# A change to a kernel

A Trainium2 kernel in raw Bass. Each change is traced through the code before it is run; then its result is given, and at the end why.

## The inputs

The reference program's inputs, by name, type and shape:

~~~text
x: float32 [64, 64, 256]
ctx_2048: float32 [64, 64, 256]
L0_xattn_Wn: float32 [64, 64]
L0_xattn_bn: float32 [64]
L0_xattn_Wm: float32 [64, 64]
L0_xattn_bm: float32 [64]
L0_xattn_Wl: float32 [64, 64]
L0_xattn_bl: float32 [64]
L0_xattn_Wo: float32 [64, 64]
L0_xattn_bo: float32 [64]
L1_xattn_ln1_scale: float32 [256]
L1_xattn_ln1_offset: float32 [256]
L1_xattn_wq1: float32 [256, 2048]
L1_xattn_bq1: float32 [2048]
L1_xattn_wk1: float32 [256, 2048]
L1_xattn_bk1: float32 [2048]
L1_xattn_wv1: float32 [256, 2048]
L1_xattn_bv1: float32 [2048]
L1_xattn_wo1: float32 [2048, 256]
L1_xattn_bo1: float32 [256]
L1_xattn_bias_k1: float32 [1, 1, 16, 128]
L1_xattn_bias_v1: float32 [1, 1, 16, 128]
L1_xattn_ln2_scale: float32 [256]
L1_xattn_ln2_offset: float32 [256]
L1_xattn_wq2: float32 [256, 2048]
L1_xattn_bq2: float32 [2048]
L1_xattn_wk2: float32 [256, 2048]
L1_xattn_bk2: float32 [2048]
L1_xattn_wv2: float32 [256, 2048]
L1_xattn_bv2: float32 [2048]
L1_xattn_wo2: float32 [2048, 256]
L1_xattn_bo2: float32 [256]
L1_xattn_bias_k2: float32 [1, 1, 16, 128]
L1_xattn_bias_v2: float32 [1, 1, 16, 128]
L1_xattn_ln_mlp_scale: float32 [256]
L1_xattn_ln_mlp_offset: float32 [256]
L1_xattn_w_fc1: float32 [256, 1024]
L1_xattn_b_fc1: float32 [1024]
L1_xattn_w_fc2: float32 [1024, 256]
L1_xattn_b_fc2: float32 [256]
~~~

## The kernel

This version passes the check below. Parts that the changes do not touch are left out, as marked.

~~~python
import concourse.bass as bass
from concourse import mybir
F32 = mybir.dt.float32
F32R = mybir.dt.float32r
ACT = mybir.ActivationFunctionType
ALU = mybir.AluOpType
AX = mybir.AxisListType
P = 128
BATCH, Q, D = 64, 64, 256
H, K, F = 16, 128, 1024
LAYERS = 2
TOK = 512
BLOCKS = BATCH * Q // TOK
PAIRS = TOK // P
DC = D // P
HG = 4
GROUPS = H // HG
SLOTS = GROUPS * PAIRS
KEYS = Q + 1
FT = F // P
EPS = 1e-5
SCALE = float(K) ** -0.5
ZPAIRS = BATCH // 2
ZX, ZS = 8, 4
ZAHEAD = 6
def projections(slot, last):
    if slot < 12:
        uses = ([("Q", slot + 4, 0)], [("K", slot + 4, 0)], [("V", slot + 3, 0)])
    elif slot == 12:
        uses = ([("X", 0, 1)], [("X", 1, 1)], [("V", 15, 0), ("X", 2, 1)])
    elif slot == 13:
        uses = ([("Q", 0, 1)], [("X", 3, 1), ("Q", 1, 1)], [("K", 0, 1), ("V", 0, 1)])
    elif slot == 14:
        uses = ([("K", 1, 1)], [("Q", 2, 1), ("K", 2, 1)], [("V", 1, 1)])
    else:
        uses = ([("Q", 3, 1)], [("K", 3, 1)], [("V", 2, 1)])
    if last and slot >= 11:
        uses = {11: ([("Q", 15, 0)], [("K", 15, 0)], []),
                12: ([("X", 0, 1)], [("X", 1, 1)], [("V", 14, 0)]),
                13: ([], [("V", 15, 0)], [("X", 2, 1)]),
                14: ([], [("X", 3, 1)], [])}.get(slot, ([], [], []))
    return uses
FIRST_X = [("X", n, 0) for n in range(4)]
EARLY = {SLOTS: ("Q", 0, 1), SLOTS + 1: ("Q", 1, 1)}
PROLOGUE = [("K", 0, 0), ("Q", 2, 0), ("V", 0, 0), ("K", 1, 0), ("Q", 3, 0), ("K", 2, 0),
            ("V", 1, 0), ("K", 3, 0), ("V", 2, 0)]
TOP_SPLITS = [("k", 0), ("v", 0)]
PROLOGUE_SPLITS = {("V", 0, 0): ("k", 1), ("V", 1, 0): ("v", 1), ("V", 2, 0): ("k", 2)}
SLOT_SPLITS = {0: [("o", 0)], 1: [("v", 2)], 2: [("o", 1)], 3: [("k", 3)], 5: [("v", 3)], 6: [("o", 2)], 7: [("o", 3)]}
Q_SPLIT_SLOT = 13
SPARSE = 13
def bank_plan(uses, first_bank, before):
    seq = list(before)
    plan = {}
    for n, use in enumerate(uses):
        plan[use] = ((first_bank + n) % 2, seq[-2] if len(seq) > 1 else None)
        seq.append(use)
    return plan
def block_plan(last):
    uses = [u for s in range(SLOTS) for part in projections(s, last) for u in part]
    return bank_plan(uses + (list(EARLY.values()) if last else []), len(PROLOGUE) % 2, PROLOGUE[-2:])
def first_block_plan():
    return bank_plan(FIRST_X + [("Q", 0, 0), ("Q", 1, 0)] + PROLOGUE, 0, [])
def split_now(slot, first, last):
    if first:
        return SLOT_SPLITS.get(slot, [])
    return [("q", slot - Q_SPLIT_SLOT)] if last and slot >= Q_SPLIT_SLOT else []
def ge(engine, sem, value):
    if isinstance(value, int) and value <= 0:
        return
    engine.wait_ge(sem, value)
def ge_apart(engine, sem, value, apart):
    engine.wait_ge(sem, value)
    engine.sem_inc(apart, 1)
class Space:
    def __init__(self, nc, at):
        self.nc, self.at = nc, at
    def put(self, name, shape, dtype=F32, at=None):
        size = 4
        for n in shape[1:]:
            size *= n
        if at is None:
            at = self.at
            self.at += (size + 31) // 32 * 32
        t = self.nc.alloc_sbuf_tensor_at(name, shape, dtype, offset=at)
        t_at = at
        return t, t_at
def build(nc, x, ctx, zw, zb, weights, rows, ln, bo, b2, out):
    base = (nc.sbuf_base + 31) // 32 * 32
    sp = Space(nc, base)
    w_hi, w_lo, w_raw, w_at = {}, {}, {}, {}
    PIECE = DC * HG * K
    for n in "qkvo":
        w_hi[n], w_at[n] = sp.put("w_hi_" + n, [P, GROUPS, PIECE], F32R)
        w_lo[n], lo_at = sp.put("w_lo_" + n, [P, GROUPS, PIECE], F32R)
        w_raw[n], _ = sp.put("w_raw_" + n, [P, GROUPS, PIECE], F32, lo_at)
    q_sb, shared_at = sp.put("q_sb", [P, 2, HG, TOK])
    k_sb, _ = sp.put("k_sb", [P, 2, HG, 2 * PAIRS, KEYS])
    v_sb, v_at = sp.put("v_sb", [P, PAIRS, HG * K])
    rows_sb, _ = sp.put("rows_sb", [P, K], F32, v_at + 2 * HG * K * 4)
    h_hi, _ = sp.put("h_hi", [P, DC, TOK], F32R)
    h_lo, _ = sp.put("h_lo", [P, DC, TOK], F32R)
    c_hi, _ = sp.put("c_hi", [P, DC, TOK], F32R)
    c_lo, shared_end = sp.put("c_lo", [P, DC, TOK], F32R)
    shared_end += DC * TOK * 4
    x_st, _ = sp.put("x_st", [P, PAIRS, D])
    kv_st, _ = sp.put("kv_st", [P, PAIRS, D])
    ln_bc, _ = sp.put("ln_bc", [P, 2, D])
# ... lines 109 to 148 left out
    assert zs.at <= v_at + 2 * HG * K * 4
    g_hi, _ = sp.put("g_hi", [P, FT, TOK], F32R, w_at["k"])
    g_lo, _ = sp.put("g_lo", [P, FT, TOK], F32R, w_at["k"] + 16384)
    g_raw, _ = sp.put("g_raw", [P, 4, TOK], F32, w_at["v"])
    b2_bc, _ = sp.put("b2_bc", [P, D], F32, w_at["v"] + 8192)
    ps_pr = [nc.alloc_psum_tensor(f"ps_pr{i}", [P, 512], F32) for i in range(2)]
    ps_l = nc.alloc_psum_tensor("ps_l", [P, 2, 512], F32)
    ps_t = nc.alloc_psum_tensor("ps_t", [P, 512], F32)
    ps_c = nc.alloc_psum_tensor("ps_c", [P, 512], F32)
    ps_o = [nc.alloc_psum_tensor(f"ps_o{i}", [P, 512], F32) for i in range(2)]
    scr = nc.dram_tensor("x_scratch", (3 * BLOCKS, TOK, D), F32, kind="Internal").ap()
# ... lines 160 to 164 left out
    q_mm k_mm v_mm x_mm q_ev k_ev v_ev x_hi_ev x_ev bias_col qk_done max_done sub_done exp_done sum_done rec_done norm_done
    t_done pt_ev pv_done cxhi_done cxlo_done o_done pbt_done pbt_ev fin_done xout_done
    m_bld m_xld m_rld m_sto m_st m_mv m_eps m_rs m_xn m_aff m_xh m_x m_xhi m_xlo
    m_fc1 m_gelu m_ghi m_glo m_fc2 m_res m_out""".split()
    S = type("Semaphores", (), {n: nc.alloc_semaphore(n) for n in names})
    z_ld = [S.z_ld0, S.z_ld1, S.z_ld2, S.z_ld3]
# ... lines 171 to 181 left out
    def evac_of(use, gb):
        kind, idx, nxt = use
        sem = {"Q": S.q_ev, "K": S.k_ev, "V": S.v_ev, "X": S.x_ev}[kind]
        return sem, (gb + nxt) * (4 if kind == "X" else SLOTS) + idx + 1
    with nc.Block() as block:
        @block.sync
        def _(e):
            def load_piece(n, group, stage):
                src = weights[4 * stage + "qkvo".index(n)].rearrange("p (g c) -> p g c", g=GROUPS)
                e.dma_start(w_raw[n][:, group, :], src[:, group, :]).then_inc(w_ld[n], 16)
            def load_w(n, stage):
                for group in range(GROUPS):
                    load_piece(n, group, stage)
            def load_rows(stage):
                e.dma_start(rows_sb[0:5 * H, :], rows[stage]).then_inc(S.rows_ld, 16)
            def load_ln(stage):
                e.dma_start(ln_bc[:], ln[stage].partition_broadcast(P)).then_inc(S.lnb_ld, 16)
            def load_bo(layer):
                e.dma_start(bw_sb[H + 1:H + 2, :], bo[layer:layer + 1, :]).then_inc(S.bo_ld, 16)
            def z_load(i, r):
                e.dma_start(z_x[:, r % ZX, :], xp[i]).then_inc(z_ld[r % ZS], 16)
                e.dma_start(z_s[:, r % ZS, :], cp[i]).then_inc(z_ld[r % ZS], 16)
            def z_store(i, r):
                e.wait_ge(S.z_outd, i + 1)
                e.dma_start(sp_pairs[i], z_o[:, r % 2, :]).then_inc(z_so[r % 2], 16)
# ... lines 207 to 239 left out
            def store_out(gb):
                e.wait_ge(S.xout_done, gb + 1)
                e.dma_start(tok(scr[gb + BLOCKS]), x_st[:]).then_inc(S.x_st_ok, 16)
            def sp_block(gb, very_first, next_context):
                if very_first:
                    e.wait_ge(S.x_mm, 2)
                else:
                    store_out(gb - 1)
                    e.wait_ge(S.x_st_ok, gb * 16)
                e.dma_start(x_st[:], tok(scr[gb + 1])).then_inc(S.x_ld, 16)
                e.wait_ge(S.x_mm, gb * 4 + 4)
                e.dma_start(kv_st[:], tok(cb[next_context])).then_inc(S.kv_ld, 16)
                e.wait_ge(S.x_mm, gb * 4 + 6)
                e.dma_start(x_st[:], tok(scr[gb])).then_inc(S.res_ld, 16)
            for layer in range(LAYERS):
# ... lines 255 to 268 left out
                if layer + 1 < LAYERS:
                    load_w("v", layer + 1)
                else:
                    e.dma_start(b2_bc[:], b2.partition_broadcast(P)).then_inc(S.m_bld, 16)
                e.wait_ge(S.pv_done, gl * SLOTS + (SLOTS - 1))
# ... lines 274 to 280 left out
            def m_load(b):
                e.dma_start(kv_st[:], tok(scr[b + m0])).then_inc(S.m_xld, 16)
# ... lines 283 to 287 left out
            def m_store(b):
                e.wait_ge(S.m_out, b * 2 + 2)
                e.dma_start(tok(ob[b]), x_st[:]).then_inc(S.m_sto, 16)
                e.wait_ge(S.m_sto, b * 16 + 16)
            def m_residual(b):
                m_store(b - 1)
                e.dma_start(x_st[:], tok(scr[b + m0])).then_inc(S.m_rld, 16)
# ... lines 295 to 301 left out
        def _(e):
# ... lines 303 to 312 left out
            def z_normalise(i, r):
                k, par = r % ZS, r % 2
                ge_apart(e, S.z_mvd, i + 1, S.apart_pool)
                e.tensor_scalar(z_rs[:, par, :], z_mv[:, par, :, 1], EPS, None, ALU.add).then_inc(S.z_eps, 1)
                e.wait_ge(S.z_eps, i + 1)
                e.tensor_tensor(z_rs[:, par, :], z_rs[:, par, :], mhalf[:, 0:2], ALU.pow).then_inc(S.z_rsd, 1)
                ge_apart(e, S.z_rsd, i + 1, S.apart_pool)
                if not (isinstance(i, int) and i == 0):
                    ge_apart(e, S.z_s1, i, S.apart_pool)
                e.tensor_scalar(z_sn[:], z_s[:, k, :], z_mv[:, par, 1, 0:1], z_rs[:, par, 1:2], ALU.subtract, ALU.mult).then_inc(S.z_norm_s, 1)
            def rstd_of(n):
                ge_apart(e, S.mv_done, n, S.apart_pool)
                e.tensor_scalar(rstd[:], mv[:, :, 1], EPS, None, ALU.add).then_inc(S.eps_done, 1)
                e.wait_ge(S.eps_done, n)
                e.tensor_tensor(rstd[:], rstd[:], mhalf[:], ALU.pow).then_inc(S.rs_done, 1)
            def affine(n):
                e.wait_ge(S.xn_done, n)
                e.tensor_tensor(x_st[:], x_st[:], ln_bc[:, 0:1, :].to_broadcast([P, PAIRS, D]), ALU.mult).then_inc(S.aff_done, 1)
                e.wait_ge(S.aff_done, n)
                e.tensor_tensor(x_st[:], x_st[:], ln_bc[:, 1:2, :].to_broadcast([P, PAIRS, D]), ALU.add).then_inc(S.xh_done, 1)
            def bias_columns(hg):
                par = hg % 2
                e.tensor_copy(k_sb[:, par, :, :, Q], bkey_c[:, HG * hg:HG * hg + HG].unsqueeze(2)
                              .to_broadcast([P, HG, 2 * PAIRS])).then_inc(S.bias_col, 1)
            def split_low(n, group, stage):
                e.wait_ge(w_hi_ok[n], stage * GROUPS + (group + 1))
                if group:
                    e.wait_ge(w_ok[n], stage * GROUPS + group)
                if n == "o" and group == 0:
                    e.wait_ge(S.bw_mm, stage + 1)
                e.tensor_tensor(w_lo[n][:, group, :], w_raw[n][:, group, :], w_hi[n][:, group, :].bitcast(F32), ALU.subtract).then_inc(w_ok[n], 1)
            def pool_block(gb, first, last, layer):
                def splits(slots):
                    for s in slots:
                        for n, group in split_now(s, first, last):
                            split_low(n, group, layer + 1 if last else layer)
                for hg in (1, 2):
                    if not (first and hg == 1):
                        ge_apart(e, S.qk_done, gb * SLOTS + PAIRS * (hg - 1), S.apart_pool)
                    bias_columns(hg)
                    splits(range(0, 5) if hg == 1 else range(5, 8))
                rstd_of(gb + 2)
                ge_apart(e, S.qk_done, gb * SLOTS + PAIRS * 2, S.apart_pool)
                bias_columns(3)
                if last:
                    e.wait_ge(S.lnb_ld, layer * 16 + 32)
                affine(gb + 2)
                if not last:
                    ge_apart(e, S.qk_done, gb * SLOTS + PAIRS * 3, S.apart_pool)
                    bias_columns(0)
# ... lines 363 to 383 left out
            def m_norm(n):
                ge_apart(e, S.m_mv, n, S.apart_pool)
                e.tensor_scalar(rstd[:], mv[:, :, 1], EPS, None, ALU.add).then_inc(S.m_eps, 1)
                e.wait_ge(S.m_eps, n)
                e.tensor_tensor(rstd[:], rstd[:], mhalf[:], ALU.pow).then_inc(S.m_rs, 1)
                e.wait_ge(S.m_xn, n)
                e.tensor_tensor(kv_st[:], kv_st[:], ln_bc[:, 0:1, :].to_broadcast([P, PAIRS, D]), ALU.mult).then_inc(S.m_aff, 1)
                e.wait_ge(S.m_aff, n)
                e.tensor_tensor(kv_st[:], kv_st[:], ln_bc[:, 1:2, :].to_broadcast([P, PAIRS, D]), ALU.add).then_inc(S.m_xh, 1)
            def m_residual(n):
                e.wait_ge(S.m_rld, n * 16)
                e.tensor_tensor(x_st[:], x_st[:], b2_bc[:].unsqueeze(1).to_broadcast([P, PAIRS, D]), ALU.add).then_inc(S.m_res, 1)
# ... lines 396 to 401 left out
        def _(e):
            def z_exp(i, par, b):
                e.wait_ge(S.z_nmx_ok, i * 2 + (b + 1))
                for tc in range(2):
                    ins = e.activation(z_p[:, par, b, tc, :], ps_l[:, b, 256 * tc:256 * tc + 256], ACT.Exp,
                                       bias=z_nmx[:, b, tc:tc + 1], accum_out=z_sum[:, b, tc:tc + 1])
                ins.then_inc(S.z_exp, 1)
            def z_ptev(i):
                e.wait_ge(S.z_t, i * 2 + 2)
                e.activation(z_pt[:, 1].rearrange("p a t -> p (a t)"), ps_c[:], ACT.Copy).then_inc(S.z_pt_ev1, 1)
            def z_evac_m(i):
                e.wait_ge(S.z_s1, i + 1)
                for b in range(2):
                    r = slice(64 * b, 64 * b + 64)
                    e.activation(z_mn[r, b, :], ps_pr[0][r, 0:256], ACT.Identity, bias=z_b[r, 0:1])
                e.activation(z_mm[:], ps_pr[0][:, 256:512], ACT.Identity, bias=z_b[:, 1:2]).then_inc(S.z_m_ev, 1)
            def z_evac_v(i, k, first=False):
                e.wait_ge(S.z_vmm, i + 1)
                if not first:
                    e.wait_ge(S.z_pv, i - 1)
                e.activation(z_v[:, k].rearrange("p a b -> p (a b)"), ps_pr[1][:, 0:256], ACT.Copy).then_inc(S.z_v_ev, 1)
            e.wait_ge(S.z_wt_mm, 1)
            e.activation(z_wt[:].rearrange("p a b -> p (a b)"), ps_pr[0][:], ACT.Copy).then_inc(S.z_wt_ev, 1)
            e.wait_ge(S.z_wl_mm, 1)
            e.activation(z_wt[:, 2, :], ps_pr[1][:, 0:128], ACT.Copy).then_inc(S.z_wl_ev, 1)
            e.activation(z_c[:], ps_pr[1][:, 128:129], ACT.Identity, bias=z_b[:, 3:4]).then_inc(S.z_bias, 1)
            e.wait_ge(S.consts_ok, 7)
            z_evac_m(0)
            z_evac_v(0, 0, True)
            plans = {last: block_plan(last) for last in (False, True)}
            first_plan = first_block_plan()
            def split_high(n, group, stage):
                if group == 0:
                    e.wait_ge(w_ld[n], (stage + 1) * 16 * GROUPS)
                e.activation(w_hi[n][:, group, :], w_raw[n][:, group, :], ACT.Copy).then_inc(w_hi_ok[n], 1)
            def evac(use, bank, gb):
                kind, idx, nxt = use
# ... lines 439 to 447 left out
                elif kind == "X":
                    dst = h_hi if idx < 2 else c_hi
                    t = 256 * (idx % 2)
                    e.wait_ge(S.x_mm, n * 4 + (idx + 1))
                    e.activation(dst[:, :, t:t + 256], ps_pr[bank][:].rearrange("p (c t) -> p c t", c=DC), ACT.Copy).then_inc(S.x_hi_ev, 1)
            def z_step(i, r, prev, nxt):
                z_exp(i, r % 2, 0)
                if prev:
                    z_ptev(i - 1)
                if nxt:
                    z_evac_m(i + 1)
                z_exp(i, r % 2, 1)
                if nxt:
                    z_evac_v(i + 1, (r + 1) % 2, r == 0)
# ... lines 462 to 474 left out
            def act_slot(gb, s, first, last, layer, plan, uses, work=True):
                B = gb * SLOTS
                def exponentials():
                    if work:
                        e.wait_ge(S.sub_done, B + (s + 1))
                        e.activation(s_sb[:], s_sb[:], ACT.Exp, scale=SCALE).then_inc(S.exp_done, 1)
                sparse = last and s >= SPARSE
                if not sparse:
                    exponentials()
                    for u in uses[0]:
                        evac(u, plan[u][0], gb)
                if not (first and s == 0):
                    e.wait_ge(S.t_done, B + s)
                    if not (first and s == 1):
                        e.wait_ge(S.pv_done, B + (s - 1))
                    e.activation(pt_sb[:], ps_t[:], ACT.Copy).then_inc(S.pt_ev, 1)
                if sparse:
                    exponentials()
                if not (first and s == 0):
                    if s in (0, SLOTS):
                        nb = gb if s == 0 else gb + 1
                        e.wait_ge(S.pbt_done, nb)
                        e.activation(pbt_sb[0:H + 2, :], ps_c[0:H + 2, :], ACT.Copy).then_inc(S.pbt_ev, 1)
                for u in uses[1]:
                    evac(u, plan[u][0], gb)
                if not (first and s == 0):
                    e.wait_ge(S.pv_done, B + s)
                    if not (first and s == 1):
                        e.wait_ge(S.o_done, B + (s - 1))
                    e.activation(cx_hi[:], ps_c[:], ACT.Copy).then_inc(S.cxhi_done, 1)
                for u in uses[2]:
                    evac(u, plan[u][0], gb)
                for n, group in split_now(s, first, last):
                    split_high(n, group, layer + 1 if last else layer)
            def act_block(gb, first, last, layer):
                for s in range(SLOTS):
                    act_slot(gb, s, first, last, layer, plans[last], projections(s, last))
            with e.Fori(0, LAYERS) as layer:
                g0 = layer * BLOCKS
                for n, group in TOP_SPLITS:
                    split_high(n, group, layer)
                e.wait_ge(S.prm_ok, layer + 1)
                for u in [("Q", 0, 0), ("Q", 1, 0)] + PROLOGUE:
                    evac(u, first_plan[u][0], g0)
                    if u in PROLOGUE_SPLITS:
                        split_high(*PROLOGUE_SPLITS[u], layer)
                act_block(g0, True, False, layer)
                with e.Fori(1, BLOCKS - 1) as b:
                    act_block(b + g0, False, False, layer)
                act_block(g0 + (BLOCKS - 1), False, True, layer)
                act_slot(g0 + (BLOCKS - 1), SLOTS, False, True, layer, None, [[], [], []], work=False)
            def m_xhi(b, i):
                e.wait_ge(S.m_x, b * 2 + (i - 1))
                e.activation(h_hi[:, :, 256 * i:256 * i + 256], ps_pr[i][:].rearrange("p (c t) -> p c t", c=DC), ACT.Copy).then_inc(S.m_xhi, 1)
            def m_gelu(b, first):
                for j in range(FT):
                    if first and j < 2:
                        e.wait_ge(S.q_mm, LAYERS * BLOCKS * SLOTS + (j + 1))
                    else:
                        e.wait_ge(S.m_fc1, b * FT + (j - 1))
                    if not (first and j < 4):
                        e.wait_ge(S.m_glo, b * FT + (j - 3))
                    e.activation(g_raw[:, j % 4, :], ps_pr[j % 2][:], ACT.Gelu, bias=prm[:, j:j + 1]).then_inc(S.m_gelu, 1)
            e.wait_ge(S.prm_ok, LAYERS + 1)
            m_gelu(0, True)
            with e.Fori(1, BLOCKS) as b:
                m_xhi(b, 0)
                m_xhi(b, 1)
                m_gelu(b, False)
        @block.vector
        def _(e):
            for half in range(2):
                e.memset(z_w[64 * half:64 * half + 64, :, 64 * (1 - half):64 * (1 - half) + 64], 0.0).then_inc(S.z_zero, 1)
            def z_stats(g, r):
                i, k, par = g * ZX + r, r % ZX, r % 2
                e.wait_ge(z_ld[r % ZS], g * (ZX // ZS * 32) + (r // ZS + 1) * 32)
                ge(e, S.z_mvd, i)
                e.bn_stats(z_st6[:, 0, :], z_x[:, k, :])
                e.bn_stats(z_st6[:, 1, :], z_s[:, r % ZS, :]).then_inc(S.z_st, 1)
                ge_apart(e, S.z_st, i + 1, S.apart_dve)
                e.bn_aggr(z_mv[:, par, 0, :], z_st6[:, 0, :])
                e.bn_aggr(z_mv[:, par, 1, :], z_st6[:, 1, :]).then_inc(S.z_mvd, 1)
            def z_normalise(g, r):
                i, k, par = g * ZX + r, r % ZX, r % 2
                e.wait_ge(S.z_rsd, i + 1)
                ge(e, S.z_s1, i)
                e.tensor_scalar(z_xn[:], z_x[:, k, :], z_mv[:, par, 0, 0:1], z_rs[:, par, 0:1], ALU.subtract, ALU.mult).then_inc(S.z_norm_x, 1)
            def z_max(i, b):
                e.wait_ge(S.z_l, i * 2 + (b + 1))
                e.reduce_max(z_nmx[:, b, :], ps_l[:, b, :].rearrange("p (a s) -> p a s", a=2), AX.X, negate=True).then_inc(S.z_nmx_ok, 1)
            def z_probs(i, par, b):
                e.wait_ge(S.z_exp, i * 2 + (b + 1))
                e.reciprocal(z_rc[:, b, :], z_sum[:, b, :]).then_inc(S.z_rec, 1)
                e.wait_ge(S.z_rec, i * 2 + (b + 1))
                for tc in range(2):
                    ins = e.tensor_scalar(z_p[:, par, b, tc, :], z_p[:, par, b, tc, :], z_rc[:, b, tc:tc + 1], None, ALU.mult)
                ins.then_inc(S.z_normd, 1)
            def z_ptev(i):
                e.wait_ge(S.z_t, i * 2 + 1)
                e.tensor_copy(z_pt[:, 0].rearrange("p a t -> p (a t)"), ps_t[:]).then_inc(S.z_pt_ev0, 1)
            def z_final(g, r):
                i, k = g * ZX + r, r % ZX
                e.wait_ge(S.z_pv, i + 1)
                ge(e, z_so[k % 2], (g * (ZX // 2) + r // 2) * 16)
                e.scalar_tensor_tensor(out=z_o[:, k % 2, :], in0=ps_o[0][:, 0:256], scalar=z_c[:, 0:1], in1=z_x[:, k, :],
                                       op0=ALU.add, op1=ALU.add).then_inc(S.z_outd, 1)
            plans = {last: block_plan(last) for last in (False, True)}
            first_plan = first_block_plan()
            def evac(use, bank, gb):
                kind, idx, nxt = use
                n = gb + nxt
                if kind == "V":
                    e.wait_ge(S.v_mm, n * SLOTS + (idx + 1))
                    e.tensor_copy(v_sb[:, idx % PAIRS, :], ps_pr[bank][:]).then_inc(S.v_ev, 1)
                elif kind == "X":
                    hi, lo = (h_hi, h_lo) if idx < 2 else (c_hi, c_lo)
                    t = 256 * (idx % 2)
                    e.wait_ge(S.x_hi_ev, n * 4 + (idx + 1))
                    e.tensor_tensor(lo[:, :, t:t + 256], ps_pr[bank][:].rearrange("p (c t) -> p c t", c=DC),
                                    hi[:, :, t:t + 256].bitcast(F32), ALU.subtract).then_inc(S.x_ev, 1)
            def ln_stats(gb, p):
                if p == 0:
                    e.wait_ge(S.x_ld, gb * 16 + 16)
                ins = e.bn_stats(st6[:, p, :], x_st[:, p, :])
                if p == PAIRS - 1:
                    ins.then_inc(S.st_done, 1)
            def ln_mean(gb):
                ge_apart(e, S.st_done, gb + 1, S.apart_dve)
                for p in range(PAIRS):
                    ins = e.bn_aggr(mv[:, p, :], st6[:, p, :])
                ins.then_inc(S.mv_done, 1)
            def ln_normalise(gb):
                e.wait_ge(S.rs_done, gb + 1)
                for p in range(PAIRS):
                    ins = e.tensor_scalar(x_st[:, p, :], x_st[:, p, :], mv[:, p, 0:1], rstd[:, p:p + 1], ALU.subtract, ALU.mult)
                ins.then_inc(S.xn_done, 1)
            def parameters(stage):
                e.wait_ge(S.rows_t, stage + 1)
                e.tensor_copy(prm[:], ps_t[:, 0:5 * H]).then_inc(S.prm_ok, 1)
            def split_low(n, group, stage):
                e.wait_ge(w_hi_ok[n], stage * GROUPS + (group + 1))
                e.tensor_tensor(w_lo[n][:, group, :], w_raw[n][:, group, :], w_hi[n][:, group, :].bitcast(F32), ALU.subtract).then_inc(w_ok[n], 1)
# ... lines 617 to 657 left out
            def x_out(gb):
                e.wait_ge(S.fin_done, gb + 1)
                e.wait_ge(S.res_ld, gb * 16 + 16)
                for i in range(2):
                    dst = x_st[:, 2 * i:2 * i + 2, :].rearrange("p a d -> p (a d)")
                    ins = e.tensor_tensor(dst, ps_o[i][:], dst, ALU.add)
                ins.then_inc(S.xout_done, 1)
            def logits(b):
                r = slice(64 * b, 64 * b + 64)
                return ps_l[r, :, 0:4 * KEYS].rearrange("p a (h c) -> p a h c", h=2)[:, :, :, KEYS * b:KEYS * b + KEYS]
            def dve_slot(gb, s, first, last, layer, plan, uses, work=True):
                B = gb * SLOTS
# ... lines 670 to 699 left out
                for u in uses[0] + uses[1]:
                    evac(u, plan[u][0], gb)
                if not (first and s == 0):
                    e.wait_ge(S.cxhi_done, B + s)
                    e.tensor_tensor(cx_lo[:], ps_c[:], cx_hi[:].bitcast(F32), ALU.subtract).then_inc(S.cxlo_done, 1)
                for u in uses[2]:
                    evac(u, plan[u][0], gb)
                if first and s == 0:
                    e.wait_ge(S.bw_mm, layer + 1)
                    e.tensor_copy(bw_sb[0:H + 1, :], ps_c[0:H + 1, 0:D]).then_inc(S.bw_ok, 1)
                if work:
                    if 4 <= s < 8:
                        ln_stats(gb + 1, s - 4)
                    elif s == 8:
                        ln_mean(gb + 1)
                    elif s == 9:
                        ln_normalise(gb + 1)
            def dve_block(gb, first, last, layer):
                for s in range(SLOTS):
                    dve_slot(gb, s, first, last, layer, plans[last], projections(s, last))
            with e.Fori(0, LAYERS) as layer:
                g0 = layer * BLOCKS
                for n, group in TOP_SPLITS:
                    split_low(n, group, layer)
                e.memset(lmat[:], 0.0).then_inc(S.l_zero, 1)
                e.wait_ge(S.l_zero, layer + 1)
                e.wait_ge(S.prm_ok, layer + 1)
                e.tensor_tensor(lmat[:].rearrange("p h c -> p (h c)")[:, 0:H * (H + 1):H + 2],
                                prm[:, 3 * H:4 * H], prm[:, 4 * H:5 * H], ALU.subtract)
                e.tensor_copy(lmat[:, :, H], prm[:, 4 * H:5 * H]).then_inc(S.lmat_ok, 1)
                for u in PROLOGUE:
                    evac(u, first_plan[u][0], g0)
                    if u in PROLOGUE_SPLITS:
                        split_low(*PROLOGUE_SPLITS[u], layer)
                dve_block(g0, True, False, layer)
                with e.Fori(1, BLOCKS - 1) as b:
                    dve_block(b + g0, False, False, layer)
                gl = g0 + (BLOCKS - 1)
                dve_block(gl, False, True, layer)
                dve_slot(gl, SLOTS, False, True, layer, None, [[], [], []], work=False)
                parameters(layer + 1)
                x_out(gl)
            def m_stats(b):
                e.wait_ge(S.m_xld, b * 16)
                for p in range(PAIRS):
                    ins = e.bn_stats(st6[:, p, :], kv_st[:, p, :])
                ins.then_inc(S.m_st, 1)
                ge_apart(e, S.m_st, b, S.apart_dve)
                for p in range(PAIRS):
                    ins = e.bn_aggr(mv[:, p, :], st6[:, p, :])
                ins.then_inc(S.m_mv, 1)
            def m_normalise(b):
                e.wait_ge(S.m_rs, b)
                for p in range(PAIRS):
                    ins = e.tensor_scalar(kv_st[:, p, :], kv_st[:, p, :], mv[:, p, 0:1], rstd[:, p:p + 1], ALU.subtract, ALU.mult)
                ins.then_inc(S.m_xn, 1)
            def m_xlo(b):
                for i in range(2):
                    t = 256 * i
                    e.wait_ge(S.m_xhi, b * 2 + (i - 1))
                    e.tensor_tensor(h_lo[:, :, t:t + 256], ps_pr[i][:].rearrange("p (c t) -> p c t", c=DC),
                                    h_hi[:, :, t:t + 256].bitcast(F32), ALU.subtract).then_inc(S.m_xlo, 1)
            def m_split(b, j):
                e.wait_ge(S.m_gelu, b * FT + (j + 1))
                e.tensor_copy(g_hi[:, j, :], g_raw[:, j % 4, :]).then_inc(S.m_ghi, 1)
                e.wait_ge(S.m_ghi, b * FT + (j + 1))
                e.tensor_tensor(g_lo[:, j, :], g_raw[:, j % 4, :], g_hi[:, j, :].bitcast(F32), ALU.subtract).then_inc(S.m_glo, 1)
            def m_outs(b, norm_next):
                e.wait_ge(S.m_res, b + 1)
                for i in range(2):
                    e.wait_ge(S.m_fc2, b * 2 + (i + 1))
                    dst = x_st[:, 2 * i:2 * i + 2, :].rearrange("p a d -> p (a d)")
                    e.tensor_tensor(dst, ps_o[i][:], dst, ALU.add).then_inc(S.m_out, 1)
                    if i == 0 and norm_next:
                        m_normalise(b + 2)
            def m_block(b, b1, b2, first=False):
                for j in range(FT):
                    m_split(b, j)
                    if first and j == 0:
                        m_stats(1)
                    if first and j == 1:
                        m_normalise(1)
                if b1:
                    m_xlo(b + 1)
                if b2:
                    m_stats(b + 2)
                m_outs(b, b2)
            m_block(0, True, True, True)
            with e.Fori(1, BLOCKS - 2) as b:
                m_block(b, True, True)
            m_block(BLOCKS - 2, True, False)
            m_block(BLOCKS - 1, False, False)
        @block.tensor
        def _(e):
            e.wait_ge(S.ident_ok, 1)
            e.wait_ge(S.z_zero, 2)
            e.wait_ge(S.z_wld, 4 * 16)
            for n in range(4):
                ins = e.transpose(ps_pr[0][:, P * n:P * n + P], z_w[:, n, :], ident[:])
            ins.then_inc(S.z_wt_mm, 1)
            e.wait_ge(S.z_wt_ev, 1)
            e.matmul(ps_pr[1][:, 0:P], z_w[:, 2, :], z_wt[:, 3, :], start=True, stop=True)
            e.matmul(ps_pr[1][:, P:P + 1], z_wt[:, 3, :], z_b[:, 2:3], start=True, stop=True).then_inc(S.z_wl_mm, 1)
            e.wait_ge(S.z_wl_ev, 1)
            e.wait_ge(S.z_bias, 1)
            def z_project_x(i):
                e.wait_ge(S.z_norm_x, i + 1)
                e.matmul(ps_pr[0][:, 0:256], z_wt[:, 0, :], z_xn[:], start=True, stop=True)
            def z_project_s(i, r, first):
                e.wait_ge(S.z_norm_s, i + 1)
                e.matmul(ps_pr[0][:, 256:512], z_wt[:, 1, :], z_sn[:], start=True, stop=True).then_inc(S.z_s1, 1)
                if not first:
                    e.wait_ge(S.z_v_ev, i)
                for sc in range(2):
                    ins = e.matmul(ps_pr[1][:, P * sc:P * sc + P], z_s[:, r % ZS, P * sc:P * sc + P], z_wt[:, 2, :], start=True, stop=True)
                ins.then_inc(S.z_vmm, 1)
            def z_logits(i, first):
                e.wait_ge(S.z_m_ev, i + 1)
                for b in range(2):
                    if not first:
                        e.wait_ge(S.z_exp, i * 2 + (b - 1))
                    for tc in range(2):
                        ins = e.matmul(ps_l[:, b, 256 * tc:256 * tc + 256], z_mn[:, b, P * tc:P * tc + P], z_mm[:], start=True, stop=True)
                    ins.then_inc(S.z_l, 1)
            def z_transposes(i, par, first):
                for b in range(2):
                    e.wait_ge(S.z_normd, i * 2 + (b + 1))
                    if not first:
                        e.wait_ge(z_pt_ev[b], i)
                    dst = ps_t if b == 0 else ps_c
                    for sc in range(2):
                        for tc in range(2):
                            o = 256 * sc + P * tc
                            ins = e.transpose(dst[:, o:o + P], z_p[:, par, b, tc, P * sc:P * sc + P], ident[:])
                    ins.then_inc(S.z_t, 1)
            def z_values(i, k, first):
                e.wait_ge(S.z_v_ev, i + 1)
                for b in range(2):
                    e.wait_ge(z_pt_ev[b], i + 1)
                if not first:
                    e.wait_ge(S.z_outd, i)
                for b in range(2):
                    for sc in range(2):
                        ins = e.matmul(ps_o[0][64 * b:64 * b + 64, 0:256], z_v[:, k, sc, 64 * b:64 * b + 64], z_pt[:, b, sc, :],
                                       start=(sc == 0), stop=(sc == 1))
                ins.then_inc(S.z_pv, 1)
            plans = {last: block_plan(last) for last in (False, True)}
            first_plan = first_block_plan()
            def three(dst, pairs, inc=None):
                terms = [t for (a_hi, a_lo), (b_hi, b_lo) in pairs for t in ((a_hi, b_hi), (a_hi, b_lo), (a_lo, b_hi))]
                for n, (a, b) in enumerate(terms):
                    ins = e.matmul(dst, a, b, start=(n == 0), stop=(n == len(terms) - 1))
                if inc is not None:
                    ins.then_inc(inc, 1)
            def cols(n, c, idx):
                o = HG * K * c + K * (idx % HG)
                return w_hi[n][:, idx // HG, o:o + K], w_lo[n][:, idx // HG, o:o + K]
            def project(use, plan, gb, layer=None):
                kind, idx, nxt = use
                bank, before = plan[use]
                n = gb + nxt
                if before is not None:
                    sem, count = evac_of(before, gb)
                    e.wait_ge(sem, count)
                dst = ps_pr[bank][:]
                group = idx // HG
                if kind in "QKV" and idx % HG == 0 and layer is not None:
                    e.wait_ge(w_ok[kind.lower()], layer * GROUPS + (group + 1))
                if kind == "X":
                    src = x_st if idx < 2 else kv_st
                    if idx == 0:
                        e.wait_ge(S.xh_done, n + 1)
                    if idx == 2:
                        e.wait_ge(S.kv_ld, n * 16 + 16)
                    for c in range(DC):
                        for j in range(2):
                            o = 256 * c + P * j
                            ins = e.transpose(ps_pr[bank][:, o:o + P], src[:, 2 * (idx % 2) + j, P * c:P * c + P], ident[:])
                    ins.then_inc(S.x_mm, 1)
                    return
                if kind in "QK":
                    if idx == 0:
                        e.wait_ge(S.x_ev, n * 4 + (2 if kind == "Q" else 4))
                    w, sem = ("q", S.q_mm) if kind == "Q" else ("k", S.k_mm)
                    hi, lo = (h_hi, h_lo) if kind == "Q" else (c_hi, c_lo)
                    three(dst, [(cols(w, c, idx), (hi[:, c, :], lo[:, c, :])) for c in range(DC)], sem)
                else:
                    if idx == 0:
                        e.wait_ge(S.x_ev, n * 4 + 4)
                    t = slice(P * (idx % PAIRS), P * (idx % PAIRS) + P)
                    three(dst, [((c_hi[:, c, t], c_lo[:, c, t]), (w_hi["v"][:, group, HG * K * c:HG * K * c + HG * K], w_lo["v"][:, group, HG * K * c:HG * K * c + HG * K])) for c in range(DC)], S.v_mm)
            def transpose_rows(stage):
                e.wait_ge(S.rows_ld, stage * 16 + 16)
                e.transpose(ps_t[:, 0:5 * H], rows_sb[0:5 * H, :], ident[0:5 * H, 0:5 * H]).then_inc(S.rows_t, 1)
            def z_step(i, r, nxt):
                z_logits(i, r == 0)
                if nxt:
                    z_project_x(i + 1)
                if r > 0:
                    z_transposes(i - 1, (r - 1) % 2, r == 1)
                if nxt:
                    z_project_s(i + 1, r + 1, False)
                if r > 0:
                    z_values(i - 1, (r - 1) % 2, r == 1)
# ... lines 904 to 910 left out
            for i in range(ZPAIRS - 2, ZPAIRS):
                z_step(i, i, i + 1 < ZPAIRS)
            e.wait_ge(S.z_m_ev, ZPAIRS)
            e.wait_ge(S.z_v_ev, ZPAIRS)
            for u in FIRST_X[0:2]:
                project(u, first_plan, 0)
            z_transposes(ZPAIRS - 1, 1, False)
            z_values(ZPAIRS - 1, 1, False)
            for u in FIRST_X[2:4]:
                project(u, first_plan, 0)
            e.wait_ge(S.z_outd, ZPAIRS)
            transpose_rows(0)
            for u in [("Q", 0, 0), ("Q", 1, 0)]:
                project(u, first_plan, 0, 0)
            def o_slot(gb, s, first, layer):
                hg, p = s // PAIRS % GROUPS, s % PAIRS
                B = gb * SLOTS
                if p == 0 and layer is not None:
                    e.wait_ge(S.wo_ok, layer * GROUPS + (hg + 1))
                e.wait_ge(S.cxlo_done, B + (s + 1))
                if s == 0 and not first:
                    e.wait_ge(S.xout_done, gb)
                dst = ps_o[p // 2][:, D * (p % 2):D * (p % 2) + D]
                for hh in range(HG):
                    col = slice(P * hh, P * hh + P)
                    for n, (a, b) in enumerate(((cx_hi, w_hi["o"]), (cx_hi, w_lo["o"]), (cx_lo, w_hi["o"]))):
                        ins = e.matmul(dst, a[:, col], b[:, hg, D * hh:D * hh + D], start=(hg == 0 and p % 2 == 0 and hh == 0 and n == 0),
                                       stop=False, skip_group_check=True)
                ins.then_inc(S.o_done, 1)
            def pe_slot(gb, s, first, plan, uses, layer=None, next_layer=None, work=True, sparse=False):
                B = gb * SLOTS
                hg, p, par = s // PAIRS, s % PAIRS, s // PAIRS % 2
                if work:
                    if p == 0:
                        e.wait_ge(S.q_ev, B + (PAIRS * hg + HG))
                        e.wait_ge(S.k_ev, B + (PAIRS * hg + HG))
                        e.wait_ge(S.bias_col, gb * GROUPS + (hg + 1))
                    if not (first and s == 0):
                        e.wait_ge(S.sub_done, B + s)
                    for hh in range(HG):
                        o = 2 * KEYS * (hh % 2)
                        ins = e.matmul(ps_l[:, hh // 2, o:o + 2 * KEYS], q_sb[:, par, hh, P * p:P * p + P],
                                       k_sb[:, par, hh, 2 * p:2 * p + 2, :].rearrange("p a c -> p (a c)"), start=True, stop=True)
                    ins.then_inc(S.qk_done, 1)
                def output_part():
                    if not (first and s < 2):
                        o_slot(gb if s >= 2 else gb - 1, s - 2 if s >= 2 else s + 14, first, layer)
                    if s == SLOTS + 1 or (s == 1 and not first):
                        for pp in range(PAIRS):
                            ins = e.matmul(ps_o[pp // 2][:, D * (pp % 2):D * (pp % 2) + D], pbt_sb[:, P * pp:P * pp + P], bw_sb[:],
                                           start=False, stop=True, skip_group_check=True)
                        ins.then_inc(S.fin_done, 1)
                if not sparse:
                    output_part()
                for u in uses[0]:
                    project(u, plan, gb, next_layer if u[2] else layer)
                if not (first and s == 0) and s <= SLOTS:
                    e.wait_ge(S.norm_done, B + s)
                    if not (first and s == 1):
                        e.wait_ge(S.pt_ev, B + (s - 1))
                    for hh in range(HG):
                        ins = e.transpose(ps_t[:, P * hh:P * hh + P], p_sb[:, hh, :], ident[:])
                    ins.then_inc(S.t_done, 1)
                if sparse:
                    output_part()
                if s % SLOTS == 0 and not (first and s == 0):
                    for pp in range(PAIRS):
                        ins = e.transpose(ps_c[0:H + 2, P * pp:P * pp + P], pb_sb[:, pp, :], ident[:])
                    ins.then_inc(S.pbt_done, 1)
                for u in uses[1]:
                    project(u, plan, gb, next_layer if u[2] else layer)
                if first and s == 0:
                    e.wait_ge(S.lmat_ok, layer + 1)
                    e.wait_ge(S.wo_ld, (layer + 1) * 16 * GROUPS)
                    for k in range(2):
                        e.wait_ge(z_so[k], 16 * ZPAIRS // 2)
                    for h in range(H):
                        ins = e.matmul(ps_c[0:H + 1, 0:D], lmat[:, h, :], w_raw["o"][:, h // HG, D * (h % HG):D * (h % HG) + D],
                                       start=(h == 0), stop=(h == H - 1))
                    ins.then_inc(S.bw_mm, 1)
                if first and s == 1:
                    e.wait_ge(S.bw_ok, layer + 1)
                    e.wait_ge(S.bo_ld, layer * 16 + 16)
                if not (first and s == 0) and s <= SLOTS:
                    e.wait_ge(S.pt_ev, B + s)
                    e.wait_ge(S.v_ev, B + s)
                    if s % SLOTS == 0:
                        e.wait_ge(S.pbt_ev, gb + s // SLOTS)
                    pp = (s - 1) % PAIRS
                    for hh in range(HG):
                        col = slice(P * hh, P * hh + P)
                        ins = e.matmul(ps_c[:, col], v_sb[:, pp, K * hh:K * hh + K], pt_sb[:, col], start=True, stop=True)
                    ins.then_inc(S.pv_done, 1)
                for u in uses[2]:
                    project(u, plan, gb, next_layer if u[2] else layer)
            def pe_block(gb, first, last, layer=None):
                for s in range(SLOTS):
                    pe_slot(gb, s, first, plans[last], projections(s, last), layer, sparse=last and s >= SPARSE)
            with e.Fori(0, LAYERS) as layer:
                g0 = layer * BLOCKS
                for u in PROLOGUE:
                    project(u, first_plan, g0, layer)
                pe_block(g0, True, False, layer)
                with e.Fori(1, BLOCKS - 1) as b:
                    pe_block(b + g0, False, False)
                gl = g0 + (BLOCKS - 1)
                pe_block(gl, False, True)
                pe_slot(gl, SLOTS, False, plans[True], [[EARLY[SLOTS]], [], []], next_layer=layer + 1, work=False, sparse=True)
                e.wait_ge(S.pt_ev, gl * SLOTS + SLOTS)
                transpose_rows(layer + 1)
                pe_slot(gl, SLOTS + 1, False, plans[True], [[EARLY[SLOTS + 1]], [], []], next_layer=layer + 1, work=False, sparse=True)
            def m_fc1(b, j):
                if j < 2:
                    e.wait_ge(S.m_xlo, b * 2)
                else:
                    e.wait_ge(S.m_gelu, b * FT + (j - 1))
                three(ps_pr[j % 2][:], [(cols("q", c, j), (h_hi[:, c, :], h_lo[:, c, :])) for c in range(DC)], S.m_fc1)
            def m_transposes(b, i):
                if i == 0:
                    e.wait_ge(S.m_xh, b)
                e.wait_ge(S.m_gelu, b * FT + (i - 1))
                for c in range(DC):
                    for j in range(2):
                        o = 256 * c + P * j
                        ins = e.transpose(ps_pr[i][:, o:o + P], kv_st[:, 2 * i + j, P * c:P * c + P], ident[:])
                ins.then_inc(S.m_x, 1)
            def m_fc2(b, p, tiles):
                t = slice(P * p, P * p + P)
                for j in tiles:
                    w2 = [w["q"][:, 2 + j // HG, D * (j % HG):D * (j % HG) + D] for w in (w_hi, w_lo)]
                    for n, (g, w) in enumerate(((g_hi, w2[0]), (g_hi, w2[1]), (g_lo, w2[0]))):
                        ins = e.matmul(ps_o[p // 2][:, D * (p % 2):D * (p % 2) + D], g[:, j, t], w,
                                       start=(j == 0 and n == 0), stop=(j == FT - 1 and n == 2))
                if p % 2 and tiles[-1] == FT - 1:
                    ins.then_inc(S.m_fc2, 1)
            def m_block(b, first, last):
                for j in range(2 if first else 0, FT):
                    m_fc1(b, j)
                if first:
                    e.wait_ge(S.xout_done, LAYERS * BLOCKS)
                else:
                    e.wait_ge(S.m_out, b * 2)
                e.wait_ge(S.m_glo, b * FT + (FT - 2))
                m_fc2(b, 0, range(FT - 2))
                for j in (FT - 2, FT - 1):
                    e.wait_ge(S.m_glo, b * FT + (j + 1))
                    m_fc2(b, 0, range(j, j + 1))
                if not last:
                    m_transposes(b + 1, 0)
                    m_transposes(b + 1, 1)
                for p in range(1, PAIRS):
                    m_fc2(b, p, range(FT))
            e.wait_ge(S.wq_ok, (LAYERS + 1) * GROUPS)
            m_block(0, True, False)
            with e.Fori(1, BLOCKS - 1) as b:
                m_block(b, False, False)
            m_block(BLOCKS - 1, False, True)
def kernel(**inputs):
    import numpy as np
    import concourse.bacc as bacc
    from concourse.bass_utils import run_bass_kernel_spmd
    a = {k: np.asarray(v) for k, v in inputs.items()}
    z = lambda n: a["L0_xattn_" + n]
    w = lambda n: a["L1_xattn_" + n]
    heads = lambda n: w(n).reshape(H, K)
    grouped = lambda m: m.reshape(DC, P, -1, HG * K).transpose(1, 2, 0, 3).reshape(P, -1)
    by_rows = lambda m: m.reshape(-1, P, D).transpose(1, 0, 2).reshape(P, -1)
    arrays = {
        "x": a["x"].reshape(BATCH * Q, D),
        "ctx": a["ctx_2048"].reshape(BATCH * Q, D),
        "zw": np.stack([z("Wn"), z("Wm"), z("Wl"), z("Wo")]),
        "zb": np.stack([z("bn"), z("bm"), z("bl"), z("bo")], axis=1),
        "weights": np.stack([part for i in (1, 2) for part in (grouped(w(f"wq{i}")), grouped(w(f"wk{i}")), grouped(w(f"wv{i}")),
                                                               by_rows(w(f"wo{i}")))]
                            + [np.concatenate([grouped(w("w_fc1")), by_rows(w("w_fc2"))], axis=1)]),
        "rows": np.stack([np.concatenate([heads(f"{n}{i}") for n in ("bq", "bk", "bias_k", "bias_v", "bv")]) for i in (1, 2)]
                         + [np.concatenate([w("b_fc1").reshape(FT, P), np.zeros((5 * H - FT, P), np.float32)])]),
        "ln": np.stack([np.stack([w(f"{n}_scale"), w(f"{n}_offset")]) for n in ("ln1", "ln2", "ln_mlp")]),
        "bo": np.stack([w("bo1"), w("bo2")]),
        "b2": w("b_fc2"),
    }
    arrays = {k: np.ascontiguousarray(v) for k, v in arrays.items()}
    nc = bacc.Bacc("TRN2", target_bir_lowering=False, num_devices=1)
    args = {k: nc.dram_tensor(k, v.shape, mybir.dt.from_np(v.dtype), kind="ExternalInput").ap() for k, v in arrays.items()}
    out = nc.dram_tensor("out", (BATCH * Q, D), F32, kind="ExternalOutput").ap()
    build(nc, out=out, **args)
    r = run_bass_kernel_spmd(nc, [arrays], core_ids=[0])
    return r.results[0]["out"].reshape(BATCH, Q, D)
~~~

## The check

Each version is built for the chip and then run in the instruction-level simulator with its race detector on. The run must end, and the outputs must be finite and agree with the reference within bounds. A version can fail by a data race, a semaphore race, a deadlock, NaN or inf, wrong values, a read of memory that it has not written, or a refusal by the build. The simulator fills memory that was never written with NaN and refuses most reads of bytes that still belong to an earlier tile.

## Change 1, to the kernel above

~~~diff
--- before.py
+++ after.py
@@ -42,7 +42,7 @@
     return uses
 FIRST_X = [("X", n, 0) for n in range(4)]
 EARLY = {SLOTS: ("Q", 0, 1), SLOTS + 1: ("Q", 1, 1)}
-PROLOGUE = [("K", 0, 0), ("Q", 2, 0), ("V", 0, 0), ("K", 1, 0), ("Q", 3, 0), ("K", 2, 0),
+PROLOGUE = [("Q", 2, 0), ("Q", 3, 0), ("K", 0, 0), ("V", 0, 0), ("K", 1, 0), ("K", 2, 0),
             ("V", 1, 0), ("K", 3, 0), ("V", 2, 0)]
 TOP_SPLITS = [("k", 0), ("v", 0)]
 PROLOGUE_SPLITS = {("V", 0, 0): ("k", 1), ("V", 1, 0): ("v", 1), ("V", 2, 0): ("k", 2)}
@@ -535,6 +535,8 @@
                     if not (first and j < 4):
                         e.wait_ge(S.m_glo, b * FT + (j - 3))
                     e.activation(g_raw[:, j % 4, :], ps_pr[j % 2][:], ACT.Gelu, bias=prm[:, j:j + 1]).then_inc(S.m_gelu, 1)
+                    e.wait_ge(S.m_gelu, b * FT + (j + 1))
+                    e.activation(g_hi[:, j, :], g_raw[:, j % 4, :], ACT.Copy).then_inc(S.m_ghi, 1)
             e.wait_ge(S.prm_ok, LAYERS + 1)
             m_gelu(0, True)
             with e.Fori(1, BLOCKS) as b:
@@ -760,8 +762,6 @@
                     e.tensor_tensor(h_lo[:, :, t:t + 256], ps_pr[i][:].rearrange("p (c t) -> p c t", c=DC),
                                     h_hi[:, :, t:t + 256].bitcast(F32), ALU.subtract).then_inc(S.m_xlo, 1)
             def m_split(b, j):
-                e.wait_ge(S.m_gelu, b * FT + (j + 1))
-                e.tensor_copy(g_hi[:, j, :], g_raw[:, j % 4, :]).then_inc(S.m_ghi, 1)
                 e.wait_ge(S.m_ghi, b * FT + (j + 1))
                 e.tensor_tensor(g_lo[:, j, :], g_raw[:, j % 4, :], g_hi[:, j, :].bitcast(F32), ALU.subtract).then_inc(S.m_glo, 1)
             def m_outs(b, norm_next):
@@ -775,9 +775,9 @@
             def m_block(b, b1, b2, first=False):
                 for j in range(FT):
                     m_split(b, j)
-                    if first and j == 0:
+                    if first and j == 3:
                         m_stats(1)
-                    if first and j == 1:
+                    if first and j == 5:
                         m_normalise(1)
                 if b1:
                     m_xlo(b + 1)
@@ -971,12 +971,13 @@
                     for hh in range(HG):
                         ins = e.transpose(ps_t[:, P * hh:P * hh + P], p_sb[:, hh, :], ident[:])
                     ins.then_inc(S.t_done, 1)
-                if sparse:
-                    output_part()
                 if s % SLOTS == 0 and not (first and s == 0):
+                    e.wait_ge(S.cxlo_done, B + (s - 1))
                     for pp in range(PAIRS):
                         ins = e.transpose(ps_c[0:H + 2, P * pp:P * pp + P], pb_sb[:, pp, :], ident[:])
                     ins.then_inc(S.pbt_done, 1)
+                if sparse:
+                    output_part()
                 for u in uses[1]:
                     project(u, plan, gb, next_layer if u[2] else layer)
                 if first and s == 0:
@@ -1055,10 +1056,10 @@
                 for j in (FT - 2, FT - 1):
                     e.wait_ge(S.m_glo, b * FT + (j + 1))
                     m_fc2(b, 0, range(j, j + 1))
-                if not last:
-                    m_transposes(b + 1, 0)
-                    m_transposes(b + 1, 1)
                 for p in range(1, PAIRS):
+                    if p == (2 if first else 1) and not last:
+                        m_transposes(b + 1, 0)
+                        m_transposes(b + 1, 1)
                     m_fc2(b, p, range(FT))
             e.wait_ge(S.wq_ok, (LAYERS + 1) * GROUPS)
             m_block(0, True, False)
~~~

### Trace

1. The diff, in order.
 - `PROLOGUE` is reordered to Q2, Q3, K0, V0, K1, K2, V1, K3, V2. This touches the `ps_pr` banks, `q_ev/k_ev/v_ev`, and `q_sb/k_sb/v_sb`.
 - `m_gelu` on ScalarE gains a wait on `m_gelu` and a Copy from `g_raw` into `g_hi` that increments `m_ghi`.
 - `m_split` on VectorE loses its `m_gelu` wait and its `g_hi` copy.
 - `m_stats(1)` and `m_normalise(1)` move from j = 0, 1 to j = 3, 5 (`st6`, `mv`, `kv_st`).
 - In `pe_slot` the sparse `output_part()` moves behind the `pbt` transposes, which gain a wait on `cxlo_done`.
 - `m_transposes(b+1, ...)` move into the p loop, at p = 2 for the first block and p = 1 otherwise.

2. Prologue banks. `bank_plan` alternates from 0: X0..X3 take 0,1,0,1, then Q0:0, Q1:1, Q2:0, Q3:1, K0:0, V0:1, K1:0, K2:1, V1:0, K3:1, V2:0. Does each project wait for the reader of its own bank? `before` is `seq[-2]`: Q2 waits on Q0's `q_ev` (g0*16+1), Q3 on Q1, K0 on Q2, V0 on Q3, K1 on K0, K2 on V0's `v_ev` (g0*16+1), V1 on K1, K3 on K2, V2 on V1. Each is the previous user of that bank. Idx rises within Q, K and V separately, so idx+1 is the right count. The list's length (9) and its tail (K3, V2) are unchanged, so `block_plan` is the same.

3. Prologue operands. Q2 now precedes the `x_ev` n*4+4 wait that K0 carried. Q reads `h_hi/h_lo`, and Q0 already waited `x_ev` n*4+2. K0 still waits n*4+4 and w_ok["k"], and V0 still waits w_ok["v"]. The `("k",1)` split hangs on V0, behind K0 on ScalarE; K4 needs it only in slot 0. ScalarE runs Q0, Q1, Q2, Q3, K0 in PE's order and VectorE meets V0, V1, V2 in order, so there is no cycle. In layer 1, `q_sb` half 0 was last read in slots 8 to 11 of the previous block, long before.

4. Layer 0 lays q_sb, k_sb and the start of v_sb over the z buffers. Q3 is now written earlier than K0. PE waits `z_outd` for ZPAIRS = 32 before Q0, which orders the engine reads in front of every Q evacuation. The `z_o` stores are DMA reads; their placement and the Q/K evacuation body are left out. PE's printed z_so wait sits after the whole prologue in both orders, so it separates neither from Q2/Q3. No printed line shows an overlap.

5. New Copy into `g_hi`. The operands are SBUF fp32 in and F32R out, the form `split_high` already uses with `ACT.Copy`. Its source was written by the preceding Gelu on the same queue; `e.wait_ge(S.m_gelu, b * FT + (j + 1))` waits for that write: b=0, j=0 gives 1; b=7, j=7 gives 64, and the Gelus have incremented exactly that many.

6. Could ScalarE overwrite `g_hi[:, j]` of block b while PE's fc2 of block b-1 still reads it? VectorE used to be held by `m_outs(b-1)`, and ScalarE has no such wait. Gelu(b,j) waits `m_fc1 >= b*8 + j - 1`. Block 0 emits 6 increments and later blocks 8, so fc1(b,j) is number 8b+j-1: b=1, j=0 gives 7, the first fc1 of block 1. PE issues it after every `m_fc2(0, ...)`, and the Trainium skill's TensorE page states that matmuls start and complete in program order. So fc2's reads are over. The same count holds for b=4 (31) and b=7 (55).

7. Block 0 of `g_hi` lies on `w_at["k"]`, which is w_hi_k: 4*1024*4 = 16384 bytes against g_hi's 8*512*4 = 16384. The last reader of w_hi_k is K15 of the last block, in slot 11. Gelu(0,0) waits q_mm of EARLY Q0, in slot 16, later on PE. The low splits that read w_hi_k finished before the K projections that waited `w_ok`. The earlier writer gives no overlap.

8. `m_split` now waits only `m_ghi >= 8b+j+1`. That increment comes from the Copy, which itself waited for the Gelu, so `g_raw` and `g_hi` are both complete. Reuse of `g_raw[:, j % 4]`: Gelu j waits m_glo 8b+j-3, meaning split j-4 is done, which in turn followed Copy j-4. PE reads `g_hi` after `m_glo`, which carries `m_ghi` with it. `g_lo` is still written by VectorE behind `m_outs`.

9. Circular waits in block 0: Gelu 4 needs m_glo 1, which needs m_ghi 1, already posted. fc1(0,4) needs m_gelu 3. VectorE at j=3 runs `m_stats(1)`, needing only m_xld 16; at j=5 `m_normalise(1)` needs m_rs 1 from GpSimd, which needs m_mv 1. Between them stand splits 4 and 5, fed by fc1(0,4..5), which wait for no norm. `m_stats(2)` rewrites `mv` after `m_rs` 1, so GpSimd's read is finished.

10. First-block transposes at p=2: they wait m_xh 1, which follows VectorE's j=5, and m_gelu 7 and 8, so both `ps_pr` banks are drained. fc2(0,1) posts m_fc2 = 1 earlier. VectorE meanwhile waits in `m_xlo(1)` for m_xhi 1, then m_x 1. PE reaches the transposes without needing VectorE beyond m_glo 8. fc2's p=0/1 groups are closed before ps_o[0] is read, and p=2/3 use ps_o[1]. For other blocks p=1 is the old position.

11. `pe_slot`: in slot 16 the transposes overwrite `ps_c`, holding slot 15's pv. `output_part` used to stand in front and wait, in `o_slot(gb, 14)`, for cxlo_done B+15. The added wait is B+(16-1) = B+15. At s=0 it is B-1, equal to what o_slot(gb-1, 14) already waited. Can B+15 be reached? VectorE slot 15 needs cxhi B+15, which needs pv_done B+15 and o_done B+14, the latter from PE slot 15. It can. Slot 16's cx_hi needs o_done B+15, issued by the moved `output_part`, still ahead of that slot's pv. Slots 13 to 15 have no pbt part, so their order is the same.

12. Weighing: each moved piece keeps an equivalent guard. The riskiest new access is ScalarE's write of `g_hi` against PE's fc2 reads of the previous block; `e.wait_ge(S.m_fc1, b * FT + (j - 1))` closes it. The remaining doubt is the left-out evacuation and z placement. The forecast is that the version passes.

Verdict before the run: it passes the check (chance of passing: 90 in 100).

### Result

The version passed the check.

## Why change 1 passed

A near version failed with a data race:

~~~text
PsumBankConflict: PSUM bank conflict (core 0): PE WRITE(ps_c) and the earlier Activation READ(ps_c) both use PSUM bank 5, partitions 0-31, and nothing orders them: the earlier instruction is Activation instruction #990 and engine PE is only synchronized with Activation instructions through #989.
Prior Instruction I-1843 : ACT Activation wait:S[o_done]>=R[Activation_tmp_1743] out=[dt.float32r@cx_hi_76_set:[[512, 128], [1, 512]]] in=[dt.float32@ps_c_set:[[512, 128], [1, 512]], 0, 1, 0] func=ActivationFunctionType.Copy  update:S[cxhi_done]++1
[cut]
~~~

From that version to this one:

~~~diff
--- before.py
+++ after.py
@@ -973,4 +973,5 @@
                     ins.then_inc(S.t_done, 1)
                 if s % SLOTS == 0 and not (first and s == 0):
+                    e.wait_ge(S.cxlo_done, B + (s - 1))
                     for pp in range(PAIRS):
                         ins = e.transpose(ps_c[0:H + 2, P * pp:P * pp + P], pb_sb[:, pp, :], ident[:])
~~~

The likeliest place to break is slot 16 of the last block. The change puts the `ps_c[0:H + 2, ...]` transposes ahead of `output_part()`. Before the change, `o_slot(gb, 14)` stood in front of them with `e.wait_ge(S.cxlo_done, B + (s + 1))`, value B+15. That wait ordered the transposes behind both readers of the previous `ps_c` contents: ScalarE's `cx_hi` Copy, which posts `cxhi_done`, and VectorE's `cx_lo` subtract, which waits for `cxhi_done` and posts `cxlo_done`.

The new line `e.wait_ge(S.cxlo_done, B + (s - 1))` gives the same B+15. Slot 15 can post it without slot 16: it needs `o_done` B+14, from PE's slot 15. At s = 0 the value is B-1, which the non-sparse `output_part()` has already waited for.

The near version lacks only that line. Its message names PE WRITE(ps_c) against Activation #990, the Copy into `cx_hi` that updates `cxhi_done`, with PE synchronized only through #989; slot 16 is the likely place. The rule comes from the message: two engines on one PSUM bank and the same partitions must be ordered. The Trainium skill's PSUM page states the same per bank and quadrant, and says the chip raises an error instead of arbitrating. No chip run is shown.

The trace in hindsight. The forecast was right. Step 11 decided it: it found the lost B+15 wait, matched it to the new line and showed that the value can be reached. Step 12 ranked the `g_hi` write as the riskiest access, while the near version's run shows the `ps_c` overwrite breaking once its wait is missing; step 11 had already closed that one. Step 4 rested on left-out lines, the placement of the z buffers and the Q/K evacuation, and left that overlap open. The pass settles it for the simulator, as it does the block 0 wait chain of steps 9 and 10. The chip is not run.

To carry over. When PSUM writes are moved ahead of a call whose inner wait guarded that bank, check that a wait of the same value, covering every engine that still reads the bank, now stands before the writes and can be met without the moved call.
